# A change to a kernel

A Trainium2 kernel in raw Bass. Each change is traced through the code before it is run; then its result is given, and at the end why.

## The inputs

From the reference program:

~~~python
kernel_name = 'mk_adaln_ffn_d1_seqx_r4_67fd82'
~~~

The reference program's inputs, by name, type and shape:

~~~text
x: float32 [2, 1024, 256]
itok_B_0_7: int32 [2]
L0_cond_wi: float32 [1024, 256]
L0_cond_wo: float32 [256, 1024]
L0_cond_common_wi_a: float32 [16, 256]
L0_cond_common_wi_b: float32 [1024, 16]
L0_cond_common_wo_a: float32 [16, 1024]
L0_cond_common_wo_b: float32 [256, 16]
L0_cond_experts_wi_a: float32 [8, 16, 256]
L0_cond_experts_wi_b: float32 [8, 1024, 16]
L0_cond_experts_wo_a: float32 [8, 16, 1024]
L0_cond_experts_wo_b: float32 [8, 256, 16]
L0_ffn_gate_w: float32 [256, 8]
L0_ffn_w1: float32 [8, 256, 1024]
L0_ffn_b1: float32 [8, 1024]
L0_ffn_w2: float32 [8, 1024, 256]
L0_ffn_b2: float32 [8, 256]
~~~

## The kernel

This version passes the check below. Parts that the changes do not touch are left out, as marked.

~~~python
from contextlib import ExitStack
import concourse.bass as bass
from concourse import mybir
F32 = mybir.dt.float32
F32R = mybir.dt.float32r
BF16 = mybir.dt.bfloat16
I32 = mybir.dt.int32
ALU = mybir.AluOpType
ACT = mybir.ActivationFunctionType
AX_X = mybir.AxisListType.X
P = 128
TOK = 512
ALPHA = 2.0
TOP_K = 2
def build(nc, ids, xT, wiT, woT, lora, gate, w1, w2, b12, outT):
    D, NTOK = xT.shape
    F = wiT.shape[1]
    E = w1.shape[0]
    NB = ids.shape[1]
    KD = D // P
    FB = F // P
    SEQ = NTOK // NB
    NT = SEQ // TOK
    LR = lora.shape[1]
    G = LR // 3
    assert KD == 2 and NT == 2 and NB == 2 and FB == 8 and D == 2 * P
    SETS = FB // 2
    SW = 2 * P
    STAGES = [(0, None), (1, None), (0, 0), (0, 1), (1, 0), (1, 1)]
    NSET = SETS * len(STAGES)
    N_COND = SETS * NB
    def seq_of(q):
        return STAGES[q // SETS][0]
    def pick_of(q):
        return STAGES[q // SETS][1]
    def cond(q):
        return q < N_COND
    GROUP_FIRST = [0, SETS, N_COND, N_COND + TOP_K * SETS]
    GROUP_LAST = [g - 1 for g in GROUP_FIRST[1:]] + [NSET - 1]
    PLAIN = range(N_COND)
    PLAIN_TILES = [(0, 0), (1, 0), (0, 1), (1, 1)]
    SEVEN_TILES = [(0, 0), (1, 1), (1, 0), (0, 1)]
    SEVEN = ["m1", "m6", "m2", "m7", "m5", "m4", "m3"]
    def seven(q):
        return q not in PLAIN
    def tiles(q):
        return SEVEN_TILES if seven(q) else PLAIN_TILES
    def sevens_before(q):
        return sum(seven(n) for n in range(q))
    def ups_before(q):
        return sum(7 if seven(n) else 4 for n in range(q))
    def up_count(q, what):
        return ups_before(q) + (SEVEN.index(what) if seven(q) else what) + 1
    S1, S3, S2, S4 = 4, 5, 6, 7
    T1, T3, T2, T4 = 4, 5, 6, 7
    OPERANDS = {"m1": (0, 0), "m2": (2, 2), "m3": (S4, 3), "m4": (3, T4), "m5": (S1, T1), "m6": (S2, T2),
                "m7": (S3, T3)}
    PRODUCTS = []
# ... lines 59 to 62 left out
    def product_count(side, q):
        return PRODUCTS.index((side, q)) + 1
    TOTAL_AT = {5: 0, 9: 1}
    LOGITS_AT = {5: 0, 10: 1}
    EXP_AT = {5: 0, 11: 1}
    FIRST_AT = {6: 0, 11: 1}
    SECOND_AT = {6: 0, 11: 1}
    MIX_B2_AT = {13: 0, 20: 1}
    READY_SEQ = [1, 0, 1]
    RAW_HI_AT = {1: [(0, 0), (0, 1)], 5: [(1, 0), (1, 1)], 9: [(2, 0)], 10: [(2, 1)]}
    RAW_LO_AT = {2: [(0, 0), (0, 1)], 3: [(0, 2), (0, 3)], 6: [(1, 0), (1, 1), (1, 2), (1, 3)],
                 11: [(2, 0), (2, 1)], 12: [(2, 2), (2, 3)]}
    SUM_AT = {5: [(1, 0), (1, 1), (1, 2), (1, 3)], 9: [(2, 0), (2, 1)], 10: [(2, 2), (2, 3)]}
    SUM_HI_AT = {6: [(1, 0), (1, 1)], 12: [(2, 0)], 13: [(2, 1)]}
    SUM_LO_AT = {7: [(1, 0), (1, 1), (1, 2), (1, 3)], 13: [(2, 0), (2, 1)], 14: [(2, 2), (2, 3)]}
    LORA_HI_AT = {1: [(0, 4)], 2: [(1, 0), (1, 1)], 3: [(1, 2), (1, 3)], 4: [(1, 4)]}
    LORA_LO_AT = {0: [(0, 3), (0, 2)], 1: [(0, 4)], 2: [(1, 0)], 3: [(1, 1), (1, 2)], 4: [(1, 3), (1, 4)]}
    NU, ND = 3, 3
    NLOT = SETS + 1
    LOT = 2 * SW
    WARM_UP = 12
    with ExitStack() as ctx:
        def sb(name, shape, dt=F32):
            return ctx.enter_context(nc.sbuf_tensor(name, shape, dt))
        def sem(name):
            return ctx.enter_context(nc.semaphore(name))
        hid_ps = ctx.enter_context(nc.psum_tensor("hid_ps", [P, 4, TOK], F32))
        out_ps = ctx.enter_context(nc.psum_tensor("out_ps", [P, KD * NT, TOK], F32))
        x_sb = sb("x_sb", [P, KD, NTOK])
        y_sb = sb("y_sb", [P, KD, SEQ])
        zeros = y_sb[:, 0, 0:TOK // 2].bitcast(BF16)
        t_sum = sb("t_sum", [P, 4, TOK])
        act_hi = sb("act_hi", [P, NB, 8, TOK], F32R)
        act_lo = sb("act_lo", [P, NB, 8, TOK], F32R)
        up_raw = sb("up_raw", [P, NU, 8 * P])
        up_hi = sb("up_hi", [P, NU, 8 * P], F32R)
        up_lo = sb("up_lo", [P, NU, 8 * P], F32R)
        down_raw = sb("down_raw", [P, ND, 2 * D])
        down_hi = sb("down_hi", [P, ND, 2 * D], F32R)
# ... lines 102 to 129 left out
        mixed_b2 = sb("mixed_b2", [P, NB, 2, KD])
        chosen = sb("chosen", [P, NB, TOP_K], I32)
        s_zero, s_rank, s_gate, s_out = sem("s_zero"), sem("s_rank"), sem("s_gate"), sem("s_out")
        s_x0 = [sem(f"s_x0{kd}") for kd in range(KD)]
        s_x0b, s_x1 = sem("s_x0b"), sem("s_x1")
        s_lora_first, s_lora_second = sem("s_lora_first"), sem("s_lora_second")
        s_up_raw = [sem(f"s_up_raw{n}") for n in range(NU)]
        s_down_raw = [sem(f"s_down_raw{n}") for n in range(ND)]
# ... lines 138 to 142 left out
        s_r1, s_gelu, s_hid_hi, s_up_hi, s_down_hi, s_y, s_raw_hi, s_sum_hi, s_lhi, s_exp = (
            sem(n) for n in ("s_r1", "s_gelu", "s_hid_hi", "s_up_hi", "s_down_hi", "s_y", "s_raw_hi", "s_sum_hi",
                             "s_lhi", "s_exp"))
        s_x0hi, s_up0hi = sem("s_x0hi"), sem("s_up0hi")
        s_r2, s_r3, s_add, s_hid_lo, s_merge, s_raw_lo, s_sum_lo, s_fin, s_final = (
            sem(n) for n in ("s_r2", "s_r3", "s_add", "s_hid_lo", "s_merge", "s_raw_lo", "s_sum_lo", "s_fin", "s_final"))
        s_up0lo, s_merge0, s_tok = sem("s_up0lo"), sem("s_merge0"), sem("s_tok")
        s_ones, s_term, s_term_hi, s_term_lo = (sem(n) for n in ("s_ones", "s_term", "s_term_hi", "s_term_lo"))
        s_route, s_nmax, s_pick, s_mix, s_b2 = (sem(n) for n in ("s_route", "s_nmax", "s_pick", "s_mix", "s_b2"))
        s_x0lo = [sem(f"s_x0lo{kd}") for kd in range(KD)]
        s_sums, s_up_lo, s_down_lo, s_t = (sem(n) for n in ("s_sums", "s_up_lo", "s_down_lo", "s_t"))
        def f32(ap):
            return ap.bitcast(F32)
        def half(b, t):
            return slice(b * SEQ + t * TOK, b * SEQ + (t + 1) * TOK)
        def block(n, width=P):
            return slice(n * width, (n + 1) * width)
        def up_width(q):
            return 8 * P if seven(q) else 4 * P
        def const_at(b):
            return b * 2 * LOT
        def set_at(b, i):
            return const_at(b) + SW if i == 0 else 2 * NB * LOT + (i - 1) * LOT
        def down_factor_at(b, i):
            return const_at(b) + LOT + SW if i == 0 else set_at(b, i) + SW
        def lot_at(b, lot):
            return const_at(b) + lot * LOT if lot < 2 else 2 * NB * LOT + (lot - 2) * LOT
        def lora_lo(eng, b, lot, n):
            is_a = (n == 0) == (lot == 0)
            rows = slice(G, 2 * G) if is_a else slice(2 * G, 3 * G)
            to = slice(lot_at(b, lot) + n * SW, lot_at(b, lot) + (n + 1) * SW)
            raw = slice(lot * LOT + n * SW, lot * LOT + (n + 1) * SW)
            eng.tensor_tensor(lora_st[rows, to], lora_raw[rows, raw], f32(lora_st[rows, to]), ALU.subtract)\
               .then_inc(s_llo[b][lot], 1)
        LORA_HI = [(0, 1), (0, 0), (0, 3), (0, 2)] + [lot for q in sorted(LORA_HI_AT) for lot in LORA_HI_AT[q]]
        def lots_of(side, q):
            i = q % SETS
            own = i + 1 if i else (0 if side == "u" else 1)
            return sorted({0 if side == "u" else 1, own})
        def load_up(eng, q):
            n, i = q % NU, q % SETS
            eng.dma_start(up_raw[:, n, 0:4 * P].rearrange("p (k f) -> p k f", k=KD),
                          wiT[:, i * SW:(i + 1) * SW].rearrange("(k p) f -> p k f", p=P)).then_inc(s_up_raw[n], 16)
        def load_down(eng, q):
            n, i = q % ND, q % SETS
            eng.dma_start(down_raw[:, n, :].rearrange("p (f d) -> p f d", d=D),
                          woT[i * SW:(i + 1) * SW, :].rearrange("(f p) d -> p f d", p=P)).then_inc(s_down_raw[n], 16)
        def load_x0(eng, kd):
            eng.dma_start(x_sb[:, kd, half(0, 0)], xT[kd * P:(kd + 1) * P, half(0, 0)]).then_inc(s_x0[kd], 16)
        def up_lo_made(q):
            return (s_up0lo, KD) if q == 0 else (s_up_lo, q)
        def x0_low(eng, kd, t):
            eng.wait_ge(s_x0hi, t * KD + kd + 1)
            eng.tensor_tensor(act_lo[:, 0, kd * NT + t, :], x_sb[:, kd, half(0, t)],
                              f32(act_hi[:, 0, kd * NT + t, :]), ALU.subtract).then_inc(s_x0lo[kd], 1)
        def raw_low(eng, p, m):
            b = READY_SEQ[p]
            eng.wait_ge(s_raw_hi, KD * p + m // NT + 1)
            eng.tensor_tensor(act_lo[:, b, m, :], raw_tile(p, m // NT, m % NT), f32(act_hi[:, b, m, :]),
                              ALU.subtract).then_inc(s_raw_lo, 1)
        def sum_low(eng, p, m):
            b = READY_SEQ[p]
            eng.wait_ge(s_sum_hi, 2 * (p - 1) + m // 2 + 1)
            eng.tensor_tensor(act_lo[:, b, 4 + m, :], t_sum[:, m, :], f32(act_hi[:, b, 4 + m, :]),
                              ALU.subtract).then_inc(s_sum_lo, 1)
        def raw_tile(p, kd, t):
            return x_sb[:, kd, half(1, t)] if p == 0 else y_sb[:, kd, t * TOK:(t + 1) * TOK]
        ENDS = [(0, 0), (1, 0), (0, 1), (1, 1)]
        FINAL = [(0, 0, slice(0, TOK)), (1, 0, slice(0, TOK)), (0, 1, slice(0, TOK)),
                 (1, 1, slice(0, TOK // 2)), (1, 1, slice(TOK // 2, TOK))]
        def store_final(eng, n):
            kd, t, cols = FINAL[n]
            at = half(NB - 1, t).start
            eng.wait_ge(s_final, n + 1)
            eng.dma_start(outT[kd * P:(kd + 1) * P, at + cols.start:at + cols.stop],
                          x_sb[:, kd, at + cols.start:at + cols.stop]).then_inc(s_out, 16)
        program = ctx.enter_context(nc.Block())
        @program.sync
        def _(eng):
            def number(ap):
                return eng.value_load(ap, min_val=0, max_val=E - 1)
            def load_lora(b, lot, e):
                if b:
                    eng.wait_ge(s_llo[0][lot], 2)
                cols = block(lot, LOT)
                eng.dma_start(lora_raw[:, cols], lora[bass.ds(e, 1), :, cols].rearrange("e r c -> (e r) c"))\
                   .then_inc(s_lora[b][lot], 16)
            def next_up(q):
                if q >= NU:
                    eng.wait_ge(*up_lo_made(q - NU))
                load_up(eng, q)
            def next_down(q):
                if q >= ND:
                    eng.wait_ge(s_down_lo, q - ND + 1)
                load_down(eng, q)
            e = number(ids[0:1, 0:1])
            eng.dma_start(lora_first[:, :], lora[bass.ds(e, 1), 0:G, 0:LOT].rearrange("e r c -> (e r) c"))\
               .then_inc(s_lora_first, 16)
            eng.dma_start(lora_second[:, :], lora[bass.ds(e, 1), 0:G, 2 * LOT:2 * LOT + SW].rearrange("e r c -> (e r) c"))\
               .then_inc(s_lora_second, 16)
            load_x0(eng, 1)
            next_up(1)
            eng.dma_start(x_sb[:, :, half(0, 1)], xT[:, half(0, 1)].rearrange("(k p) t -> p k t", p=P))\
               .then_inc(s_x0b, 16)
            load_lora(0, 1, e)
            next_down(0)
            load_lora(0, 0, e)
            load_lora(0, 3, e)
            next_up(2)
            load_lora(0, 2, e)
            next_down(1)
            load_lora(0, 4, e)
            eng.dma_start(x_sb[:, :, SEQ:2 * SEQ], xT[:, SEQ:2 * SEQ].rearrange("(k p) t -> p k t", p=P))\
               .then_inc(s_x1, 16)
            next_down(2)
            next_up(3)
# ... lines 259 to 273 left out
            for b in range(NB):
                for k in range(TOP_K):
# ... lines 276 to 279 left out
                    for i in range(SETS):
                        q = N_COND + (TOP_K * b + k) * SETS + i
                        eng.wait_ge(*up_lo_made(q - NU))
                        src = w1[bass.ds(e_bk, 1), :, i * SW:(i + 1) * SW].rearrange("e (k p) f -> p (e k) f", p=P)
                        eng.dma_start(up_raw[:, q % NU, 0:4 * P].rearrange("p (k f) -> p k f", k=KD), src)\
                           .then_inc(s_up_raw[q % NU], 16)
                        eng.wait_ge(s_down_lo, q - ND + 1)
                        src = w2[bass.ds(e_bk, 1), i * SW:(i + 1) * SW, :].rearrange("e (f p) d -> p (e f) d", p=P)
                        eng.dma_start(down_raw[:, q % ND, :].rearrange("p (f d) -> p f d", d=D), src)\
                           .then_inc(s_down_raw[q % ND], 16)
            for n, (kd, t) in enumerate(ENDS):
                eng.wait_ge(s_fin, n + 1)
                eng.dma_start(outT[kd * P:(kd + 1) * P, half(0, t)], x_sb[:, kd, half(0, t)]).then_inc(s_out, 16)
            for n in (0, 2, 4):
                store_final(eng, n)
            eng.wait_ge(s_out, 16 * (len(ENDS) + len(FINAL)))
        @program.gpsimd
        def _(eng):
            for e in range(E):
                ins = eng.memset(rank[:, e:e + 1], float(E - e))
            ins.then_inc(s_rank, 1)
            sums = [0]
            def weight_sums(q):
                w, n = up_raw[:, q % NU, :], q % NU
                eng.wait_ge(s_up_raw[n], 16 * (q // NU + 1))
                eng.tensor_tensor(w[:, block(S3)], w[:, block(0)], w[:, block(1)], ALU.subtract)
                eng.tensor_tensor(w[:, block(S1)], w[:, block(1)], w[:, block(3)], ALU.add).then_inc(s_sums, 1)
                sums[0] += 1
                eng.wait_ge(s_sums, sums[0])
                eng.tensor_tensor(w[:, block(S2)], w[:, block(S1)], w[:, block(0)], ALU.subtract).then_inc(s_sums, 1)
                sums[0] += 1
                eng.wait_ge(s_sums, sums[0])
                eng.tensor_tensor(w[:, block(S4)], w[:, block(2)], w[:, block(S2)], ALU.subtract).then_inc(s_sums, 1)
                sums[0] += 1
            def up_low(q):
                n = q % NU
                eng.wait_ge(s_up_hi, q)
                for at in range(0, up_width(q), 4 * P):
                    cols = slice(at, at + 4 * P)
                    ins = eng.tensor_tensor(up_lo[:, n, cols], up_raw[:, n, cols], f32(up_hi[:, n, cols]), ALU.subtract)
                ins.then_inc(s_up_lo, 1)
            def down_low(q):
                n = q % ND
                eng.wait_ge(s_down_hi, q + 1)
                eng.tensor_tensor(down_lo[:, n, :], down_raw[:, n, :], f32(down_hi[:, n, :]), ALU.subtract)\
                   .then_inc(s_down_lo, 1)
# ... lines 326 to 335 left out
            def token_sums(q):
                for p, m in SUM_AT.get(q, ()):
                    token_sum(p, m)
            def lora_low(b, lot):
                eng.wait_ge(s_lhi, LORA_HI.index((b, lot)) + 1)
                for n in range(2):
                    lora_lo(eng, b, lot, n)
                    eng.wait_ge(s_llo[b][lot], n + 1)
# ... lines 344 to 353 left out
            def term_low(b):
                eng.wait_ge(s_term_hi, b + 1)
                if b:
                    eng.wait_ge(s_logit, b)
                eng.tensor_tensor(term_lo[:, :, :], term[:, :, :], f32(term_hi[:, :, :]), ALU.subtract)\
                   .then_inc(s_term_lo, 1)
            def after(sem_count):
                eng.wait_ge(*sem_count)
            def lora_lows(q):
                for b, lot in LORA_LO_AT.get(q, ()):
                    lora_low(b, lot)
            x0_low(eng, 1, 0)
            up_low(1)
            x0_low(eng, 1, 1)
            after((s_x0lo[1], NT))
            lora_low(0, 1)
            down_low(0)
            after((s_down_lo, 1))
            lora_lows(0)
# ... lines 373 to 407 left out
        def _(eng):
            def x0_high(kd):
                eng.wait_ge(s_x0[kd], 16)
                eng.activation(act_hi[:, 0, kd * NT, :], x_sb[:, kd, half(0, 0)], ACT.Copy).then_inc(s_x0hi, 1)
            def x0b_high(kd):
                eng.wait_ge(s_x0b, 16)
                eng.activation(act_hi[:, 0, kd * NT + 1, :], x_sb[:, kd, half(0, 1)], ACT.Copy).then_inc(s_x0hi, 1)
            def lora_high(b, lot):
                eng.wait_ge(s_lora[b][lot], 16)
                if b and lot >= 2:
                    eng.wait_ge(s_prod, product_count("d", lot - 1))
                eng.activation(lora_st[:, block(0, LOT).start + lot_at(b, lot):lot_at(b, lot) + LOT],
                               lora_raw[:, block(lot, LOT)], ACT.Copy).then_inc(s_lhi, 1)
            def up0_high(kd):
                eng.wait_ge(s_merge0, kd + 1)
                cols = block(kd, SW)
                eng.activation(up_hi[:, 0, cols], up_raw[:, 0, cols], ACT.Copy).then_inc(s_up0hi, 1)
            def up_high(q):
                n = q % NU
                if seven(q):
                    eng.wait_ge(s_sums, 3 * (sevens_before(q) + 1))
                else:
                    eng.wait_ge(s_merge, product_count("u", q))
                if q >= NU:
                    eng.wait_ge(s_up, ups_before(q - NU + 1))
                eng.activation(up_hi[:, n, 0:up_width(q)], up_raw[:, n, 0:up_width(q)], ACT.Copy).then_inc(s_up_hi, 1)
            def down_high(q):
                n = q % ND
                if cond(q):
                    eng.wait_ge(s_merge, product_count("d", q))
                else:
                    eng.wait_ge(s_down_raw[n], 16 * (q // ND + 1))
                if q >= ND:
                    eng.wait_ge(s_down, 4 * (q - ND + 1))
                eng.activation(down_hi[:, n, :], down_raw[:, n, :], ACT.Copy).then_inc(s_down_hi, 1)
            def first_copy(q):
                n = sevens_before(q)
                eng.wait_ge(s_up, up_count(q, "m1"))
                if n:
                    eng.wait_ge(s_r2, n)
                eng.activation(r1_sb[:, :], hid_ps[:, 0, :], ACT.Copy).then_inc(s_r1, 1)
            def tile_ready(q, j):
                if not seven(q):
                    eng.wait_ge(s_up, up_count(q, j))
                elif j == 0:
                    eng.wait_ge(s_up, up_count(q, "m2"))
                else:
                    eng.wait_ge(s_add, 3 * sevens_before(q) + j)
            def gelu(q, j):
                b, k, f = seq_of(q), pick_of(q), 2 * (q % SETS) + tiles(q)[j][0]
                if q % SETS == 0 and j == 0:
                    eng.wait_ge(s_bias[b][k], 16)
                tile_ready(q, j)
                eng.activation(hid_ps[:, j, :], hid_ps[:, j, :], ACT.Gelu, bias=bias_sb[:, b, k, f:f + 1])\
                   .then_inc(s_gelu, 1)
            def hid_high(q, j):
                if q:
                    eng.wait_ge(s_down, 4 * (q - 1) + j + 1)
                if cond(q):
                    tile_ready(q, j)
                    eng.activation(hid_hi[:, j, :], hid_ps[:, j, :], ACT.Relu).then_inc(s_hid_hi, 1)
                else:
                    b, k = seq_of(q), pick_of(q)
                    if q % SETS == 0 and j == 0:
                        eng.wait_ge(s_mix, TOP_K * b + k + 1)
                    eng.wait_ge(s_gelu, 4 * (q - N_COND) + j + 1)
                    eng.activation(hid_hi[:, j, :], hid_ps[:, j, :], ACT.Copy, scale=mix[:, b, k:k + 1])\
                       .then_inc(s_hid_hi, 1)
# ... lines 476 to 484 left out
            def raw_high(p, kd):
                b = READY_SEQ[p]
                if p == 0:
                    eng.wait_ge(s_x1, 16)
                    src = x_sb[:, kd, SEQ:2 * SEQ]
                else:
                    eng.wait_ge(s_y, NT * KD * p)
                    eng.wait_ge(s_up, ups_before(SETS * p))
                    src = y_sb[:, kd, :]
                eng.activation(act_hi[:, b, kd * NT:(kd + 1) * NT, :].rearrange("p t c -> p (t c)"), src, ACT.Copy)\
                   .then_inc(s_raw_hi, 1)
            def sum_high(p, n):
                b = READY_SEQ[p]
                eng.wait_ge(s_t, 4 * (p - 1) + 2 * (n + 1))
                eng.activation(act_hi[:, b, 4 + 2 * n:6 + 2 * n, :], t_sum[:, 2 * n:2 * n + 2, :], ACT.Copy)\
                   .then_inc(s_sum_hi, 1)
            def term_high(b):
                eng.wait_ge(s_term, b + 1)
                if b:
                    eng.wait_ge(s_logit, b)
                eng.activation(term_hi[:, :, :], term[:, :, :], ACT.Copy).then_inc(s_term_hi, 1)
            def router_exp(b):
                eng.wait_ge(s_nmax, b + 1)
                eng.activation(expo[:, :], logit[:, :], ACT.Exp, bias=neg_max[:, 0:1],
                               accum_out=exp_sum[:, 0:1]).then_inc(s_exp, 1)
            def others(q):
                for b, lot in LORA_HI_AT.get(q, ()):
                    lora_high(b, lot)
                for p, kd in RAW_HI_AT.get(q, ()):
                    raw_high(p, kd)
                for p, n in SUM_HI_AT.get(q, ()):
                    sum_high(p, n)
            load_x0(eng, 0)
            load_up(eng, 0)
            x0_high(0)
            x0_high(1)
            up0_high(0)
            up0_high(1)
            up_high(1)
            x0b_high(0)
            x0b_high(1)
            hid_high(0, 0)
            hid_high(0, 1)
            lora_high(0, 1)
            lora_high(0, 0)
            down_high(0)
            hid_high(0, 2)
            lora_high(0, 3)
            for q in range(1, NSET):
                if seven(q):
# ... lines 535 to 579 left out
        def _(eng):
            def three(out, w, a, start, stop, low_ready=None, onto=False):
                (w_h, w_l), (a_h, a_l) = w, a
                eng.matmul(out, w_h, a_h, start=start, stop=False, skip_group_check=onto)
                eng.matmul(out, w_h, a_l, start=False, stop=False, skip_group_check=onto)
                if low_ready:
                    eng.wait_ge(*low_ready)
                return eng.matmul(out, w_l, a_h, start=False, stop=stop, skip_group_check=onto)
            def up_product(q, w, a, bank, start, stop, low_ready=None, onto=False):
                b, n = seq_of(q), q % NU
                return three(hid_ps[:, bank, :], (up_hi[:, n, block(w)], up_lo[:, n, block(w)]),
                             (act_hi[:, b, a, :], act_lo[:, b, a, :]), start, stop, low_ready, onto)
            def bank_free(q, bank):
                if q:
                    eng.wait_ge(s_hid_lo, 4 * (q - 1) + bank + 1)
                if bank == 0 and q - 1 in LOGITS_AT:
                    eng.wait_ge(s_nmax, LOGITS_AT[q - 1] + 1)
                if bank == 3 and 1 <= q < N_COND:
                    eng.wait_ge(s_merge, product_count("d", q))
# ... lines 599 to 608 left out
            def first_low(q):
                return up_lo_made(q)
            def first_pair(t):
                for kd in range(KD):
                    eng.wait_ge(s_x0hi, t * KD + kd + 1)
                    eng.wait_ge(s_up0hi, kd + 1)
                    for f in range(2):
                        w = up_hi[:, 0, block(kd * 2 + f)]
                        eng.matmul(hid_ps[:, 2 * t + f, :], w, act_hi[:, 0, kd * NT + t, :], start=(kd == 0), stop=False)
                    eng.wait_ge(s_x0lo[kd], t + 1)
                    for f in range(2):
                        w = up_hi[:, 0, block(kd * 2 + f)]
                        eng.matmul(hid_ps[:, 2 * t + f, :], w, act_lo[:, 0, kd * NT + t, :], start=False, stop=False)
                for f in range(2):
                    for kd in range(KD):
                        eng.wait_ge(s_up0lo, kd + 1)
                        ins = eng.matmul(hid_ps[:, 2 * t + f, :], up_lo[:, 0, block(kd * 2 + f)],
                                         act_hi[:, 0, kd * NT + t, :], start=False, stop=(kd == KD - 1))
                    ins.then_inc(s_up, 1)
            def plain_tile(q, j):
                f, t = PLAIN_TILES[j]
                bank_free(q, j)
                for kd in range(KD):
                    ins = up_product(q, kd * 2 + f, kd * NT + t, j, kd == 0, kd == KD - 1,
                                     first_low(q) if j + kd == 0 else None)
                ins.then_inc(s_up, 1)
            def one_of_seven(q, what, bank, start):
                if start:
                    bank_free(q, bank)
                up_product(q, *OPERANDS[what], bank, start, True, first_low(q) if what == "m1" else None,
                           onto=not start).then_inc(s_up, 1)
            def down_pair(q, j, kd):
                f, t = tiles(q)[j]
                n, bank = q % ND, kd * NT + t
                cols = slice(f * D + kd * P, f * D + (kd + 1) * P)
                mine = [m for m in range(4) if tiles(q)[m][1] == t]
                return three(out_ps[:, bank, :], (down_hi[:, n, cols], down_lo[:, n, cols]),
                             (hid_hi[:, j, :], hid_lo[:, j, :]), q in GROUP_FIRST and j == mine[0],
                             q in GROUP_LAST and j == mine[1])
            def out_free(q, j):
                g, t = GROUP_FIRST.index(q), tiles(q)[j][1]
                if g == 0:
                    eng.wait_ge(s_merge0, KD)
                    eng.wait_ge(s_merge, product_count("d", 0))
                elif g <= NB:
                    eng.wait_ge(s_y, NT * KD * (g - 1) + KD * (t + 1))
                else:
                    eng.wait_ge(s_fin, KD * (t + 1))
            def down(q, j):
                if q < 0:
                    return
                eng.wait_ge(s_hid_lo, 4 * q + j + 1)
                if j == 0:
                    eng.wait_ge(s_down_lo, q + 1)
                if q in GROUP_FIRST:
                    out_free(q, j)
                for kd in range(KD):
                    ins = down_pair(q, j, kd)
                ins.then_inc(s_down, 1)
            def last_downs():
                q = NSET - 1
                eng.wait_ge(s_down_lo, q + 1)
                for j in (0, 2):
                    eng.wait_ge(s_hid_lo, 4 * q + j + 1)
                    for kd in range(KD):
                        ins = down_pair(q, j, kd)
                        if j == 2:
                            ins.then_inc(s_done, 1)
                for kd in range(KD):
                    for j in (1, 3):
                        if kd == 0:
                            eng.wait_ge(s_hid_lo, 4 * q + j + 1)
                        ins = down_pair(q, j, kd)
                    ins.then_inc(s_done, 1)
            def raw_up_factor(q, *outs):
                eng.wait_ge(s_lora_first, 16)
# ... lines 685 to 711 left out
            def next_up_factor(q):
                if q + 1 < N_COND:
                    eng.wait_ge(s_hid_lo, 4 * q)
                    up_factor(q + 1, hid_ps[:, 3, 0:SW], hid_ps[:, 3, SW:2 * SW])
            def next_down_factor(q):
                if q < N_COND:
                    if q + 1 < N_COND:
                        eng.wait_ge(s_merge, product_count("u", q + 1))
                    else:
                        eng.wait_ge(s_hid_lo, 4 * q)
                    down_factor(q, hid_ps[:, 3, :])
# ... lines 723 to 735 left out
            def warm_up(count):
                for _ in range(count):
                    eng.matmul(hid_ps[:, 0, :], zeros[:, 0:P], zeros, start=True, stop=True)
# ... lines 739 to 782 left out
        def _(eng):
            def lora_low(b, lot):
                eng.wait_ge(s_lhi, LORA_HI.index((b, lot)) + 1)
                for n in range(2):
                    lora_lo(eng, b, lot, n)
            def merge0(kd):
                if kd == 0:
                    eng.wait_ge(s_up_raw[0], 16)
                eng.wait_ge(s_prod0, kd + 1)
                cols = block(kd, SW)
                eng.scalar_tensor_tensor(out=up_raw[:, 0, cols], in0=out_ps[:, kd, 0:SW], scalar=ALPHA,
                                         in1=up_raw[:, 0, cols], op0=ALU.mult, op1=ALU.add).then_inc(s_merge0, 1)
            def up0_low(kd):
                eng.wait_ge(s_up0hi, kd + 1)
                cols = block(kd, SW)
                eng.tensor_tensor(up_lo[:, 0, cols], up_raw[:, 0, cols], f32(up_hi[:, 0, cols]),
                                  ALU.subtract).then_inc(s_up0lo, 1)
            def merge_up(q, bank):
                w = up_raw[:, q % NU, 0:4 * P]
                eng.wait_ge(s_up_raw[q % NU], 16 * (q // NU + 1))
                eng.wait_ge(s_prod, product_count("u", q))
                eng.scalar_tensor_tensor(out=w, in0=bank, scalar=ALPHA, in1=w, op0=ALU.mult, op1=ALU.add)\
                   .then_inc(s_merge, 1)
            def merge_down(q, bank):
                w = down_raw[:, q % ND, :]
                eng.wait_ge(s_down_raw[q % ND], 16 * (q // ND + 1))
                eng.wait_ge(s_prod, product_count("d", q))
                eng.scalar_tensor_tensor(out=w, in0=bank, scalar=ALPHA, in1=w, op0=ALU.mult, op1=ALU.add)\
                   .then_inc(s_merge, 1)
            def hid_low(q, j):
                eng.wait_ge(s_hid_hi, 4 * q + j + 1)
                if cond(q):
                    scalar, op = 0.0, ALU.max
                else:
                    scalar, op = mix[:, seq_of(q), pick_of(q):pick_of(q) + 1], ALU.mult
                eng.scalar_tensor_tensor(out=hid_lo[:, j, :], in0=hid_ps[:, j, :], scalar=scalar,
                                         in1=f32(hid_hi[:, j, :]), op0=op, op1=ALU.subtract).then_inc(s_hid_lo, 1)
            def second_sum(q):
                n = sevens_before(q)
                eng.wait_ge(s_r1, n + 1)
                eng.wait_ge(s_up, up_count(q, "m6"))
                eng.tensor_tensor(r2_sb[:, :], hid_ps[:, 1, :], r1_sb[:, :], ALU.add).then_inc(s_r2, 1)
            def third_sum(q):
                n = sevens_before(q)
                eng.wait_ge(s_r2, n + 1)
                eng.wait_ge(s_up, up_count(q, "m7"))
                eng.tensor_tensor(r3_sb[:, :], hid_ps[:, 2, :], r2_sb[:, :], ALU.add).then_inc(s_r3, 1)
            def tile_sum(q, j):
                n = sevens_before(q)
                if j == 1:
                    eng.wait_ge(s_r3, n + 1)
                eng.wait_ge(s_up, up_count(q, {1: "m5", 2: "m4", 3: "m3"}[j]))
                addend, bank = (r3_sb, 3) if j == 1 else (r2_sb, j)
                eng.tensor_tensor(hid_ps[:, j, :], hid_ps[:, bank, :], addend[:, :], ALU.add).then_inc(s_add, 1)
            def result(b, t):
                q = GROUP_LAST[NB + b]
                eng.wait_ge(s_down, 4 * q + max(j for j in range(4) if tiles(q)[j][1] == t) + 1)
                eng.wait_ge(s_b2, 2 * (b + 1))
                for kd in range(KD):
                    eng.scalar_tensor_tensor(out=x_sb[:, kd, half(b, t)], in0=out_ps[:, kd * NT + t, :],
                                             scalar=mixed_b2[:, b, 1, kd:kd + 1], in1=x_sb[:, kd, half(b, t)],
                                             op0=ALU.add, op1=ALU.add).then_inc(s_fin, 1)
            links = [0]
            def link(ins):
                links[0] += 1
                ins.then_inc(s_route, 1)
                eng.wait_ge(s_route, links[0])
            max1, key1, max2, key2, inv, pair, inv_pair = (small[:, i:i + 1] for i in range(7))
            def router_start(b):
# ... lines 852 to 857 left out
                link(eng.tensor_reduce(max1, logit[:, :], AX_X, ALU.max))
                eng.tensor_scalar(neg_max[:, :], max1, -1.0, None, ALU.mult).then_inc(s_nmax, 1)
            def router_softmax(b):
                eng.wait_ge(s_exp, b + 1)
                link(eng.reciprocal(inv, exp_sum[:, :]))
                link(eng.tensor_scalar(prob[:, :], expo[:, :], inv, None, ALU.mult))
# ... lines 864 to 870 left out
            def router_first(b):
                if b == 0:
                    eng.wait_ge(s_rank, 1)
                pick(b, 0, max1, key1)
            def router_second(b):
                link(eng.tensor_scalar(onehot[:, :], rank[:, :], key1, None, ALU.is_equal))
                link(eng.scalar_tensor_tensor(out=prob[:, :], in0=onehot[:, :], scalar=-2.0, in1=prob[:, :],
                                              op0=ALU.mult, op1=ALU.add))
                pick(b, 1, max2, key2)
            def router_shares(b):
                link(eng.tensor_tensor(pair, max1, max2, ALU.add))
                link(eng.reciprocal(inv_pair, pair))
                eng.tensor_tensor(mix[:, b, 0:1], max1, inv_pair, ALU.mult).then_inc(s_mix, 1)
                eng.tensor_tensor(mix[:, b, 1:2], max2, inv_pair, ALU.mult).then_inc(s_mix, 1)
# ... lines 885 to 894 left out
            def one_low(table, q, n, low):
                for p, m in table.get(q, ())[n:n + 1]:
                    low(eng, p, m)
            eng.memset(zeros, 0.0).then_inc(s_zero, 1)
            eng.wait_ge(s_zero, 1)
            eng.tensor_scalar(ones[:, :], y_sb[:, 0, 0:P], 0.0, 1.0, ALU.mult, ALU.add).then_inc(s_ones, 1)
            x0_low(eng, 0, 0)
            merge0(0)
            merge0(1)
            up0_low(0)
            up0_low(1)
            merge_up(1, out_ps[:, 2, :])
            x0_low(eng, 0, 1)
            hid_low(0, 0)
            hid_low(0, 1)
            lora_low(0, 0)
            merge_down(0, out_ps[:, 3, :])
            hid_low(0, 2)
            for q in range(1, N_COND):
                hid_low(q - 1, 3)
                if q in FIRST_AT:
                    router_softmax(FIRST_AT[q])
# ... lines 917 to 965 left out
                    router_shares(SECOND_AT[q])
            hid_low(NSET - 1, 3)
            for n, (kd, t, cols) in enumerate(FINAL):
                at = half(NB - 1, t).start
                mine = slice(at + cols.start, at + cols.stop)
                eng.wait_ge(s_done, ENDS.index((kd, t)) + 1)
                eng.scalar_tensor_tensor(out=x_sb[:, kd, mine], in0=out_ps[:, kd * NT + t, cols],
                                         scalar=mixed_b2[:, NB - 1, 1, kd:kd + 1], in1=x_sb[:, kd, mine],
                                         op0=ALU.add, op1=ALU.add).then_inc(s_final, 1)
def kernel(**inputs):
    import numpy as np
    import concourse.bacc as bacc
    from concourse.bass_utils import run_bass_kernel_spmd
    a = {name: np.asarray(v) for name, v in inputs.items()}
    x = a["x"]
    NB, S, D = x.shape
    E, _, F = a["L0_ffn_w1"].shape
    SW = 2 * P
    def t(v):
        return np.swapaxes(v, -1, -2)
    def factors(common, own):
        rows = np.concatenate([np.broadcast_to(common, (E,) + common.shape), own], axis=1)
        return np.concatenate([rows] * 3, axis=1)
    up_a = factors(a["L0_cond_common_wi_a"], a["L0_cond_experts_wi_a"])
    up_b = factors(t(a["L0_cond_common_wi_b"]), t(a["L0_cond_experts_wi_b"]))
    down_b = factors(t(a["L0_cond_common_wo_b"]), t(a["L0_cond_experts_wo_b"]))
    down_a = factors(a["L0_cond_common_wo_a"], a["L0_cond_experts_wo_a"])
    lots = [up_a, up_b[:, :, 0:SW], down_b, down_a[:, :, 0:SW]]
    for at in range(SW, F, SW):
        lots += [up_b[:, :, at:at + SW], down_a[:, :, at:at + SW]]
    arrays = {
        "ids": a["itok_B_0_7"].reshape(1, NB),
        "xT": t(x.reshape(NB * S, D)),
        "wiT": t(a["L0_cond_wi"]),
        "woT": t(a["L0_cond_wo"]),
        "lora": np.concatenate(lots, axis=2),
        "gate": a["L0_ffn_gate_w"],
        "w1": a["L0_ffn_w1"],
        "w2": a["L0_ffn_w2"],
        "b12": np.concatenate([t(a["L0_ffn_b1"].reshape(E, F // P, P)), t(a["L0_ffn_b2"].reshape(E, D // P, P))],
                              axis=2),
    }
    nc = bacc.Bacc("TRN2", target_bir_lowering=False, num_devices=1)
    given, args = {}, []
    for name, v in arrays.items():
        v = np.ascontiguousarray(v)
        given[f"in_{name}"] = v
        args.append(nc.dram_tensor(f"in_{name}", v.shape, mybir.dt.from_np(v.dtype), kind="ExternalInput").ap())
    outT = nc.dram_tensor("outT", (D, NB * S), F32, kind="ExternalOutput").ap()
    build(nc, *args, outT)
    r = run_bass_kernel_spmd(nc, [given], core_ids=[0])
    return t(r.results[0]["outT"]).reshape(NB, S, D)
~~~

## The check

Each version is built for the chip and then run in the instruction-level simulator with its race detector on. The run must end, and the outputs must be finite and agree with the reference within bounds. A version can fail by a data race, a semaphore race, a deadlock, NaN or inf, wrong values, a read of memory that it has not written, or a refusal by the build. The simulator fills memory that was never written with NaN and refuses most reads of bytes that still belong to an earlier tile. The race detector takes semaphore waits and drains, with what follows from them, as order. Queue order serves between TensorE's matmuls and transposes, except in the row-tile case below; on another engine it does not order a compute instruction's write after an earlier compute instruction's read, whatever the distance. It also counts as data races, when nothing orders them, two engines on one PSUM bank and 32-partition quadrant, reads included; two matmuls from different row tiles of one tiling mode into one bank and quadrant; and two Pool instructions in which different Q7 cores both read or both write the same 16 partitions, the cores being counted from each operand's start partition. A wait on an engine's compute instruction covers its earlier compute instructions. Most reads of SBUF or PSUM bytes last written under another tensor's name are refused, padding included.

## Change 1, to the kernel above

~~~diff
--- before.py
+++ after.py
@@ -13,8 +13,8 @@
 ALPHA = 2.0
 TOP_K = 2
 def build(nc, ids, xT, wiT, woT, lora, gate, w1, w2, b12, outT):
-    D, NTOK = xT.shape
-    F = wiT.shape[1]
+    D, NTOK = outT.shape
+    F = wiT.shape[0] * 2 * P
     E = w1.shape[0]
     NB = ids.shape[1]
     KD = D // P
@@ -76,7 +76,7 @@
     SUM_HI_AT = {6: [(1, 0), (1, 1)], 12: [(2, 0)], 13: [(2, 1)]}
     SUM_LO_AT = {7: [(1, 0), (1, 1), (1, 2), (1, 3)], 13: [(2, 0), (2, 1)], 14: [(2, 2), (2, 3)]}
     LORA_HI_AT = {1: [(0, 4)], 2: [(1, 0), (1, 1)], 3: [(1, 2), (1, 3)], 4: [(1, 4)]}
-    LORA_LO_AT = {0: [(0, 3), (0, 2)], 1: [(0, 4)], 2: [(1, 0)], 3: [(1, 1), (1, 2)], 4: [(1, 3), (1, 4)]}
+    LORA_LO_AT = {0: [(0, 2)], 1: [(0, 4)], 2: [(1, 0)], 3: [(1, 1), (1, 2)], 4: [(1, 3), (1, 4)]}
     NU, ND = 3, 3
     NLOT = SETS + 1
     LOT = 2 * SW
@@ -88,7 +88,7 @@
             return ctx.enter_context(nc.semaphore(name))
         hid_ps = ctx.enter_context(nc.psum_tensor("hid_ps", [P, 4, TOK], F32))
         out_ps = ctx.enter_context(nc.psum_tensor("out_ps", [P, KD * NT, TOK], F32))
-        x_sb = sb("x_sb", [P, KD, NTOK])
+        x_sb = sb("x_sb", [P, NB, NT, KD, TOK])
         y_sb = sb("y_sb", [P, KD, SEQ])
         zeros = y_sb[:, 0, 0:TOK // 2].bitcast(BF16)
         t_sum = sb("t_sum", [P, 4, TOK])
@@ -149,7 +149,7 @@
         s_up0lo, s_merge0, s_tok = sem("s_up0lo"), sem("s_merge0"), sem("s_tok")
         s_ones, s_term, s_term_hi, s_term_lo = (sem(n) for n in ("s_ones", "s_term", "s_term_hi", "s_term_lo"))
         s_route, s_nmax, s_pick, s_mix, s_b2 = (sem(n) for n in ("s_route", "s_nmax", "s_pick", "s_mix", "s_b2"))
-        s_x0lo = [sem(f"s_x0lo{kd}") for kd in range(KD)]
+        s_x0lo = [[sem(f"s_x0lo{kd}{t}") for t in range(NT)] for kd in range(KD)]
         s_sums, s_up_lo, s_down_lo, s_t = (sem(n) for n in ("s_sums", "s_up_lo", "s_down_lo", "s_t"))
         def f32(ap):
             return ap.bitcast(F32)
@@ -181,20 +181,18 @@
             return sorted({0 if side == "u" else 1, own})
         def load_up(eng, q):
             n, i = q % NU, q % SETS
-            eng.dma_start(up_raw[:, n, 0:4 * P].rearrange("p (k f) -> p k f", k=KD),
-                          wiT[:, i * SW:(i + 1) * SW].rearrange("(k p) f -> p k f", p=P)).then_inc(s_up_raw[n], 16)
+            eng.dma_start(up_raw[:, n, 0:4 * P], wiT[i, :, :]).then_inc(s_up_raw[n], 16)
         def load_down(eng, q):
             n, i = q % ND, q % SETS
-            eng.dma_start(down_raw[:, n, :].rearrange("p (f d) -> p f d", d=D),
-                          woT[i * SW:(i + 1) * SW, :].rearrange("(f p) d -> p f d", p=P)).then_inc(s_down_raw[n], 16)
+            eng.dma_start(down_raw[:, n, :], woT[i, :, :]).then_inc(s_down_raw[n], 16)
         def load_x0(eng, kd):
-            eng.dma_start(x_sb[:, kd, half(0, 0)], xT[kd * P:(kd + 1) * P, half(0, 0)]).then_inc(s_x0[kd], 16)
+            eng.dma_start(x_sb[:, 0, 0, kd, :], xT[0, :, 0, kd, :]).then_inc(s_x0[kd], 16)
         def up_lo_made(q):
             return (s_up0lo, KD) if q == 0 else (s_up_lo, q)
         def x0_low(eng, kd, t):
             eng.wait_ge(s_x0hi, t * KD + kd + 1)
-            eng.tensor_tensor(act_lo[:, 0, kd * NT + t, :], x_sb[:, kd, half(0, t)],
-                              f32(act_hi[:, 0, kd * NT + t, :]), ALU.subtract).then_inc(s_x0lo[kd], 1)
+            eng.tensor_tensor(act_lo[:, 0, kd * NT + t, :], x_sb[:, 0, t, kd, :],
+                              f32(act_hi[:, 0, kd * NT + t, :]), ALU.subtract).then_inc(s_x0lo[kd][t], 1)
         def raw_low(eng, p, m):
             b = READY_SEQ[p]
             eng.wait_ge(s_raw_hi, KD * p + m // NT + 1)
@@ -206,7 +204,7 @@
             eng.tensor_tensor(act_lo[:, b, 4 + m, :], t_sum[:, m, :], f32(act_hi[:, b, 4 + m, :]),
                               ALU.subtract).then_inc(s_sum_lo, 1)
         def raw_tile(p, kd, t):
-            return x_sb[:, kd, half(1, t)] if p == 0 else y_sb[:, kd, t * TOK:(t + 1) * TOK]
+            return x_sb[:, 1, t, kd, :] if p == 0 else y_sb[:, kd, t * TOK:(t + 1) * TOK]
         ENDS = [(0, 0), (1, 0), (0, 1), (1, 1)]
         FINAL = [(0, 0, slice(0, TOK)), (1, 0, slice(0, TOK)), (0, 1, slice(0, TOK)),
                  (1, 1, slice(0, TOK // 2)), (1, 1, slice(TOK // 2, TOK))]
@@ -215,7 +213,7 @@
             at = half(NB - 1, t).start
             eng.wait_ge(s_final, n + 1)
             eng.dma_start(outT[kd * P:(kd + 1) * P, at + cols.start:at + cols.stop],
-                          x_sb[:, kd, at + cols.start:at + cols.stop]).then_inc(s_out, 16)
+                          x_sb[:, NB - 1, t, kd, cols]).then_inc(s_out, 16)
         program = ctx.enter_context(nc.Block())
         @program.sync
         def _(eng):
@@ -240,19 +238,16 @@
                .then_inc(s_lora_first, 16)
             eng.dma_start(lora_second[:, :], lora[bass.ds(e, 1), 0:G, 2 * LOT:2 * LOT + SW].rearrange("e r c -> (e r) c"))\
                .then_inc(s_lora_second, 16)
-            load_x0(eng, 1)
-            next_up(1)
-            eng.dma_start(x_sb[:, :, half(0, 1)], xT[:, half(0, 1)].rearrange("(k p) t -> p k t", p=P))\
-               .then_inc(s_x0b, 16)
+            eng.wait_ge(s_x0[1], 16)
             load_lora(0, 1, e)
+            load_lora(0, 0, e)
             next_down(0)
-            load_lora(0, 0, e)
             load_lora(0, 3, e)
             next_up(2)
             load_lora(0, 2, e)
             next_down(1)
             load_lora(0, 4, e)
-            eng.dma_start(x_sb[:, :, SEQ:2 * SEQ], xT[:, SEQ:2 * SEQ].rearrange("(k p) t -> p k t", p=P))\
+            eng.dma_start(x_sb[:, 1, :, :, :], xT[1, :, :, :, :])\
                .then_inc(s_x1, 16)
             next_down(2)
             next_up(3)
@@ -280,16 +275,14 @@
                     for i in range(SETS):
                         q = N_COND + (TOP_K * b + k) * SETS + i
                         eng.wait_ge(*up_lo_made(q - NU))
-                        src = w1[bass.ds(e_bk, 1), :, i * SW:(i + 1) * SW].rearrange("e (k p) f -> p (e k) f", p=P)
-                        eng.dma_start(up_raw[:, q % NU, 0:4 * P].rearrange("p (k f) -> p k f", k=KD), src)\
-                           .then_inc(s_up_raw[q % NU], 16)
+                        src = w1[bass.ds(e_bk, 1), i, :, :].rearrange("e p c -> (e p) c")
+                        eng.dma_start(up_raw[:, q % NU, 0:4 * P], src).then_inc(s_up_raw[q % NU], 16)
                         eng.wait_ge(s_down_lo, q - ND + 1)
-                        src = w2[bass.ds(e_bk, 1), i * SW:(i + 1) * SW, :].rearrange("e (f p) d -> p (e f) d", p=P)
-                        eng.dma_start(down_raw[:, q % ND, :].rearrange("p (f d) -> p f d", d=D), src)\
-                           .then_inc(s_down_raw[q % ND], 16)
+                        src = w2[bass.ds(e_bk, 1), i, :, :].rearrange("e p c -> (e p) c")
+                        eng.dma_start(down_raw[:, q % ND, :], src).then_inc(s_down_raw[q % ND], 16)
             for n, (kd, t) in enumerate(ENDS):
                 eng.wait_ge(s_fin, n + 1)
-                eng.dma_start(outT[kd * P:(kd + 1) * P, half(0, t)], x_sb[:, kd, half(0, t)]).then_inc(s_out, 16)
+                eng.dma_start(outT[kd * P:(kd + 1) * P, half(0, t)], x_sb[:, 0, t, kd, :]).then_inc(s_out, 16)
             for n in (0, 2, 4):
                 store_final(eng, n)
             eng.wait_ge(s_out, 16 * (len(ENDS) + len(FINAL)))
@@ -362,11 +355,8 @@
             def lora_lows(q):
                 for b, lot in LORA_LO_AT.get(q, ()):
                     lora_low(b, lot)
-            x0_low(eng, 1, 0)
+            x0_low(eng, 0, 0)
             up_low(1)
-            x0_low(eng, 1, 1)
-            after((s_x0lo[1], NT))
-            lora_low(0, 1)
             down_low(0)
             after((s_down_lo, 1))
             lora_lows(0)
@@ -408,10 +398,10 @@
         def _(eng):
             def x0_high(kd):
                 eng.wait_ge(s_x0[kd], 16)
-                eng.activation(act_hi[:, 0, kd * NT, :], x_sb[:, kd, half(0, 0)], ACT.Copy).then_inc(s_x0hi, 1)
+                eng.activation(act_hi[:, 0, kd * NT, :], x_sb[:, 0, 0, kd, :], ACT.Copy).then_inc(s_x0hi, 1)
             def x0b_high(kd):
                 eng.wait_ge(s_x0b, 16)
-                eng.activation(act_hi[:, 0, kd * NT + 1, :], x_sb[:, kd, half(0, 1)], ACT.Copy).then_inc(s_x0hi, 1)
+                eng.activation(act_hi[:, 0, kd * NT + 1, :], x_sb[:, 0, 1, kd, :], ACT.Copy).then_inc(s_x0hi, 1)
             def lora_high(b, lot):
                 eng.wait_ge(s_lora[b][lot], 16)
                 if b and lot >= 2:
@@ -486,13 +476,12 @@
                 b = READY_SEQ[p]
                 if p == 0:
                     eng.wait_ge(s_x1, 16)
-                    src = x_sb[:, kd, SEQ:2 * SEQ]
+                    src = x_sb[:, 1, :, kd, :]
                 else:
                     eng.wait_ge(s_y, NT * KD * p)
                     eng.wait_ge(s_up, ups_before(SETS * p))
-                    src = y_sb[:, kd, :]
-                eng.activation(act_hi[:, b, kd * NT:(kd + 1) * NT, :].rearrange("p t c -> p (t c)"), src, ACT.Copy)\
-                   .then_inc(s_raw_hi, 1)
+                    src = y_sb[:, kd, :].rearrange("p (t c) -> p t c", c=TOK)
+                eng.activation(act_hi[:, b, kd * NT:(kd + 1) * NT, :], src, ACT.Copy).then_inc(s_raw_hi, 1)
             def sum_high(p, n):
                 b = READY_SEQ[p]
                 eng.wait_ge(s_t, 4 * (p - 1) + 2 * (n + 1))
@@ -516,19 +505,22 @@
                     sum_high(p, n)
             load_x0(eng, 0)
             load_up(eng, 0)
+            load_x0(eng, 1)
+            eng.dma_start(x_sb[:, 0, 1, :, :], xT[0, :, 1, :, :]).then_inc(s_x0b, 16)
+            load_up(eng, 1)
             x0_high(0)
             x0_high(1)
             up0_high(0)
             up0_high(1)
-            up_high(1)
             x0b_high(0)
             x0b_high(1)
             hid_high(0, 0)
+            up_high(1)
+            lora_high(0, 1)
             hid_high(0, 1)
-            lora_high(0, 1)
             lora_high(0, 0)
+            hid_high(0, 2)
             down_high(0)
-            hid_high(0, 2)
             lora_high(0, 3)
             for q in range(1, NSET):
                 if seven(q):
@@ -615,7 +607,7 @@
                     for f in range(2):
                         w = up_hi[:, 0, block(kd * 2 + f)]
                         eng.matmul(hid_ps[:, 2 * t + f, :], w, act_hi[:, 0, kd * NT + t, :], start=(kd == 0), stop=False)
-                    eng.wait_ge(s_x0lo[kd], t + 1)
+                    eng.wait_ge(s_x0lo[kd][t], 1)
                     for f in range(2):
                         w = up_hi[:, 0, block(kd * 2 + f)]
                         eng.matmul(hid_ps[:, 2 * t + f, :], w, act_lo[:, 0, kd * NT + t, :], start=False, stop=False)
@@ -637,14 +629,14 @@
                     bank_free(q, bank)
                 up_product(q, *OPERANDS[what], bank, start, True, first_low(q) if what == "m1" else None,
                            onto=not start).then_inc(s_up, 1)
-            def down_pair(q, j, kd):
+            def down_pair(q, j, kd, low_ready=None):
                 f, t = tiles(q)[j]
                 n, bank = q % ND, kd * NT + t
                 cols = slice(f * D + kd * P, f * D + (kd + 1) * P)
                 mine = [m for m in range(4) if tiles(q)[m][1] == t]
                 return three(out_ps[:, bank, :], (down_hi[:, n, cols], down_lo[:, n, cols]),
                              (hid_hi[:, j, :], hid_lo[:, j, :]), q in GROUP_FIRST and j == mine[0],
-                             q in GROUP_LAST and j == mine[1])
+                             q in GROUP_LAST and j == mine[1], low_ready)
             def out_free(q, j):
                 g, t = GROUP_FIRST.index(q), tiles(q)[j][1]
                 if g == 0:
@@ -658,12 +650,10 @@
                 if q < 0:
                     return
                 eng.wait_ge(s_hid_lo, 4 * q + j + 1)
-                if j == 0:
-                    eng.wait_ge(s_down_lo, q + 1)
                 if q in GROUP_FIRST:
                     out_free(q, j)
                 for kd in range(KD):
-                    ins = down_pair(q, j, kd)
+                    ins = down_pair(q, j, kd, (s_down_lo, q + 1) if j + kd == 0 else None)
                 ins.then_inc(s_down, 1)
             def last_downs():
                 q = NSET - 1
@@ -839,8 +829,8 @@
                 eng.wait_ge(s_down, 4 * q + max(j for j in range(4) if tiles(q)[j][1] == t) + 1)
                 eng.wait_ge(s_b2, 2 * (b + 1))
                 for kd in range(KD):
-                    eng.scalar_tensor_tensor(out=x_sb[:, kd, half(b, t)], in0=out_ps[:, kd * NT + t, :],
-                                             scalar=mixed_b2[:, b, 1, kd:kd + 1], in1=x_sb[:, kd, half(b, t)],
+                    eng.scalar_tensor_tensor(out=x_sb[:, b, t, kd, :], in0=out_ps[:, kd * NT + t, :],
+                                             scalar=mixed_b2[:, b, 1, kd:kd + 1], in1=x_sb[:, b, t, kd, :],
                                              op0=ALU.add, op1=ALU.add).then_inc(s_fin, 1)
             links = [0]
             def link(ins):
@@ -898,18 +888,21 @@
             eng.memset(zeros, 0.0).then_inc(s_zero, 1)
             eng.wait_ge(s_zero, 1)
             eng.tensor_scalar(ones[:, :], y_sb[:, 0, 0:P], 0.0, 1.0, ALU.mult, ALU.add).then_inc(s_ones, 1)
-            x0_low(eng, 0, 0)
             merge0(0)
             merge0(1)
+            x0_low(eng, 1, 0)
             up0_low(0)
             up0_low(1)
+            x0_low(eng, 0, 1)
             merge_up(1, out_ps[:, 2, :])
-            x0_low(eng, 0, 1)
+            x0_low(eng, 1, 1)
+            lora_low(0, 1)
             hid_low(0, 0)
+            merge_down(0, out_ps[:, 3, :])
             hid_low(0, 1)
             lora_low(0, 0)
-            merge_down(0, out_ps[:, 3, :])
             hid_low(0, 2)
+            lora_low(0, 3)
             for q in range(1, N_COND):
                 hid_low(q - 1, 3)
                 if q in FIRST_AT:
@@ -966,11 +959,10 @@
                     router_shares(SECOND_AT[q])
             hid_low(NSET - 1, 3)
             for n, (kd, t, cols) in enumerate(FINAL):
-                at = half(NB - 1, t).start
-                mine = slice(at + cols.start, at + cols.stop)
+                x = x_sb[:, NB - 1, t, kd, cols]
                 eng.wait_ge(s_done, ENDS.index((kd, t)) + 1)
-                eng.scalar_tensor_tensor(out=x_sb[:, kd, mine], in0=out_ps[:, kd * NT + t, cols],
-                                         scalar=mixed_b2[:, NB - 1, 1, kd:kd + 1], in1=x_sb[:, kd, mine],
+                eng.scalar_tensor_tensor(out=x, in0=out_ps[:, kd * NT + t, cols],
+                                         scalar=mixed_b2[:, NB - 1, 1, kd:kd + 1], in1=x,
                                          op0=ALU.add, op1=ALU.add).then_inc(s_final, 1)
 def kernel(**inputs):
     import numpy as np
@@ -986,6 +978,12 @@
     def factors(common, own):
         rows = np.concatenate([np.broadcast_to(common, (E,) + common.shape), own], axis=1)
         return np.concatenate([rows] * 3, axis=1)
+    def up_sets(w):
+        w = w.reshape(w.shape[:-2] + (D // P, P, F // SW, SW))
+        return np.moveaxis(w, -2, -4).swapaxes(-3, -2).reshape(w.shape[:-4] + (F // SW, P, D // P * SW))
+    def down_sets(w):
+        w = w.reshape(w.shape[:-2] + (F // SW, SW // P, P, D))
+        return w.swapaxes(-3, -2).reshape(w.shape[:-4] + (F // SW, P, SW // P * D))
     up_a = factors(a["L0_cond_common_wi_a"], a["L0_cond_experts_wi_a"])
     up_b = factors(t(a["L0_cond_common_wi_b"]), t(a["L0_cond_experts_wi_b"]))
     down_b = factors(t(a["L0_cond_common_wo_b"]), t(a["L0_cond_experts_wo_b"]))
@@ -995,13 +993,13 @@
         lots += [up_b[:, :, at:at + SW], down_a[:, :, at:at + SW]]
     arrays = {
         "ids": a["itok_B_0_7"].reshape(1, NB),
-        "xT": t(x.reshape(NB * S, D)),
-        "wiT": t(a["L0_cond_wi"]),
-        "woT": t(a["L0_cond_wo"]),
+        "xT": x.reshape(NB, S // TOK, TOK, D // P, P).transpose(0, 4, 1, 3, 2),
+        "wiT": up_sets(t(a["L0_cond_wi"])),
+        "woT": down_sets(t(a["L0_cond_wo"])),
         "lora": np.concatenate(lots, axis=2),
         "gate": a["L0_ffn_gate_w"],
-        "w1": a["L0_ffn_w1"],
-        "w2": a["L0_ffn_w2"],
+        "w1": up_sets(a["L0_ffn_w1"]),
+        "w2": down_sets(a["L0_ffn_w2"]),
         "b12": np.concatenate([t(a["L0_ffn_b1"].reshape(E, F // P, P)), t(a["L0_ffn_b2"].reshape(E, D // P, P))],
                               axis=2),
     }
~~~

### Trace

1. Hunks, in order.
- `D, NTOK = outT.shape`, `F = wiT.shape[0] * 2 * P`: sources of the shapes.
- `LORA_LO_AT[0]` loses (0, 3).
- `x_sb` becomes [P, NB, NT, KD, TOK].
- `s_x0lo` becomes one semaphore per (kd, t).
- `load_up`, `load_down`, `load_x0`, `x0_low`, `raw_tile` and `store_final` are re-indexed.
- Sync: x0, x0b and up(1) loads go, `wait_ge(s_x0[1], 16)` comes, and lora loads are reordered.
- Sync: expert loads and output stores are re-indexed.
- Pool prologue: `x0_low(0,0)` replaces (1,0) and (1,1); `after((s_x0lo[1], NT))` and `lora_low(0,1)` go.
- Scalar: reads and `raw_high` are re-indexed; three loads are added; prologue is reordered.
- TensorE: `first_pair` uses the new semaphores. `down` moves its `s_down_lo` wait between matmuls.
- Vector: `result` and the final loop are re-indexed; prologue is reordered, gaining `lora_low(0,1)` and (0,3).
- Host: `up_sets`, `down_sets` and a transposed x.

2. Shapes. The code asserts D=256, NT=2, NB=2, FB=8, so SETS=4 and F=1024. `wiT` has first dimension F//SW = 4, and 4·256 = 1024. `outT` is (D, NB*S) = (256, 2048). The two shapes agree with the assert. `w1.shape[0]` is still E, because `up_sets` keeps leading dimensions.

3. `up_sets`: (…, D, F) reshapes to (…, k, p, i, f). `moveaxis(w, -2, -4)` gives (…, i, k, p, f), and the swap gives (…, i, p, k, f). The final reshape uses the reassigned `w.shape[:-4]`, which is () or (E,), giving (…, 4, 128, 512). The column is k*256+f, exactly what the old `"p (k f) -> p k f"` destination held. `down_sets`: (…, i, f, p, d) becomes (…, i, p, f, d), column f*256+d, as `down_pair` reads with `f * D + kd * P`. `w1[bass.ds(e_bk,1), i, :, :].rearrange("e p c -> (e p) c")` is [128, 512], matching `up_raw[:, n, 0:512]`. Weight values stay.

4. x: (NB, 2, 512, 2, 128) transposed by (0,4,1,3,2) is (b, p, t, kd, c). `xT[0, :, 0, kd, :]` is [128, 512], matching `x_sb[:, 0, 0, kd, :]`. `xT[0, :, 1, :, :]` is [128, 2, 512]; `xT[1]` is [128, 2, 2, 512]. Bytes per partition: 8·512·4 = 16384, as 2·2048·4 before. `raw_high` with p=0 reads `x_sb[:, 1, :, kd, :]` = [128, 2, 512], t outermost, into `act_hi[:, b, kd*2:kd*2+2, :]`. For p≥1 the y row is viewed in the same shape. `result`, `ENDS` stores and `FINAL` use [b, t, kd], and `cols` is 0:512, 0:256 or 256:512. Readers and writers match. Any unseen line that touched `x_sb` would have to be unchanged; the printed ones all have five indices.

5. Does moving loads to Scalar lose a guard? `load_up(eng, 1)` fills slot 1 for the first time, where `next_up(1)` took no wait either (1 < NU). x0b and x0[1] fill fresh bytes. `s_x0[1]`, `s_x0b` and `s_up_raw[1]` each get their 16 from this single DMA at this point. Sync's `wait_ge(s_x0[1], 16)` is met by Scalar's third DMA, which has no preceding wait. No cycle can pass through it.

6. `s_x0lo`. Writers: Pool (0,0); Vector (1,0), (0,1), (1,1). With one counter per kd, Pool and Vector would mix on kd=0, so a wait for 1 could be met by either. The split closes this: `wait_ge(s_x0lo[kd][t], 1)` has one producer each. `first_pair(0)` visits [0][0] and [1][0]; `first_pair(1)` visits [0][1] and [1][1].

7. Vector prologue against Scalar. Merge0(0) and (1) need `s_prod0`. `x0_low(1,0)` needs s_x0hi ≥ 2, met by `x0_high(1)`. up0_low needs `s_up0hi`, after merge0. `x0_low(0,1)` needs s_x0hi ≥ 3. Scalar reaches `x0b_high` after up0_high(1), which needs s_merge0 ≥ 2, already given. `merge_up(1)` needs the ("u",1) product. Could TensorE produce that only after `first_pair(1)`, which now needs `x0_low(1,1)` behind the merge? The earlier Vector order also had `merge_up(1)` before `x0_low(0,1)`, needed in the same pair's first half, and it ran; so the product is issued before that point. `x0_low(1,1)` needs 4.

8. `lora_low(0,1)` on Vector needs s_lhi ≥ 1, from Scalar after `hid_high(0,0)` (s_up ≥ 1) and `up_high(1)` (merge_up(1), done). `hid_low(0,0)` needs s_hid_hi ≥ 1. `merge_down(0)` needs the ("d",0) product, with `lots_of("d",0)` = {1}; its low half was just made. The merge now sits before `hid_low(0,1)` and `lora_low(0,0)`. A cycle would need TensorE to wait for s_hid_lo ≥ 2 or lot 0 before that product. The product sits in `out_ps` bank 3, and neither its lot nor its bank asks for these; the TensorE main sequence and part of `down_factor` are left out.

9. The rest: `hid_low(0,1)` needs `hid_high(0,1)` (s_up ≥ 2). `lora_low(0,0)` needs s_lhi ≥ 2; `hid_low(0,2)` needs s_hid_hi ≥ 3. `lora_low(0,3)` needs s_lhi ≥ 3, from Scalar after `down_high(0)`, whose merge_down(0) is earlier on Vector. LORA_HI starts (0,1), (0,0), (0,3), as Scalar issues them.

10. Pool. Removed wait: `after((s_x0lo[1], NT))`, between operands starting at partition 0 and `lora_lo` operands starting at 2G and G. Now x0_low(0,0), up_low(1), down_low(0) all start at 0, and `after((s_down_lo, 1))` waits on the last, covering its predecessors, before `lora_low(0,2)`. That helper still waits after each half. On Vector, lora halves have no Q7 cores; `s_llo[0][lot]` still totals 2 from one engine, so Sync's `wait_ge(s_llo[0][lot], 2)` holds.

11. The moved wait in `down`. Old: s_down_lo ≥ q+1 before any matmul, which covered `down_hi` too, since `down_low` waits s_down_hi ≥ q+1. New: for j=0, kd=0, `w_h` meets `a_h` and `a_l` first, then the wait, then `w_l`. What orders the read of `down_hi` after `down_high(q)`? Printed waits: s_hid_lo ≥ 4q+1, which covers `hid_high(q,0)`. For q=0 Scalar now issues `down_high(0)` after `hid_high(0,2)`, so s_hid_lo ≥ 1, 2 or 3 does not cover it, and `out_free` reaches only merge_down(0).

12. Can another wait cover it? s_hid_lo ≥ 4 covers `hid_high(0,3)`, which follows `down_high(0)` on Scalar. `next_up_factor(1)` waits exactly s_hid_lo ≥ 4, and `bank_free(1,3)` does too. If either precedes `down(0,0)`, the read is ordered. s_llo[0][3] covers it as well, through lora_high(0,3). For sevens, m5 fills bank 3 and waits s_hid_lo ≥ 4q. Where the TensorE loop puts `down(q-1, 0)`, and where Scalar's loop puts `down_high(q)`, is left out. The step ends open: a race if the down comes early, ordered otherwise.

13. WAR on `down_hi`: `down_high(q)` waits s_down ≥ 4(q-2), an increment after both kd. `down_lo` is refilled behind s_down_hi. Both hold with the later wait. `last_downs` keeps its wait first, and `down` passes `low_ready` only on j+kd == 0; later matmuls follow on the TensorE queue.

14. Weighing. Layout, host packing, semaphore split and prologue order close on printed lines. The riskiest access is the first `w_h` matmul in `down`, closed if a bank 3 wait of the next set (`eng.wait_ge(s_hid_lo, 4 * q)`) comes first, which the pipelined structure makes likely. A second, smaller risk is a hidden TensorE wait before the ("d",0) product. The forecast is a pass, with a data race on `down_hi` as the main alternative.

Verdict before the run: it passes the check (chance of passing: 66 in 100).

### Result

The version failed with a data race.

~~~text
RaceCondition: Single-core race (core 0)
READ(down_hi) without proper synchronization with prior op WRITE(down_hi) which is Activation instruction #18, but this READ is only synchronized with Activation instructions through #15.
Prior Instruction I-715 : ACT Activation wait:S[s_merge]>=2 out=[dt.float32r@down_hi_set:[[1536, 128], [1, 512]]] in=[dt.float32@down_raw_set:[[1536, 128], [1, 512]], 0, 1, 0] func=ActivationFunctionType.Copy  update:S[s_down_hi]++1
Current Instruction I-1467 :  PE Matmult wait:S[s_merge]>=2 out=[dt.float32@out_ps_set:[[2048, 128], [1, 512]]] in=[dt.float32r@hid_hi_set:[[2048, 128], [1, 512]], dt.float32r@down_hi_set:[[1536, 128], [1, 128]]] start_tensor_calc=True stop_tensor_calc=False tile_size=(128, 128) tile_position=(0, 0) 
~~~

## Trying a fix

Step 11 found this fault: Matmult I-1467 reads `down_hi` after `s_merge` >= 2, while `down_high(0)`, I-715 and Activation #18, lies beyond the covered #15. The repair must order the first `w_h` read after `s_down_hi` >= q + 1, leaving the `s_down_lo` wait before `w_l`.

~~~diff
--- before.py
+++ after.py
@@ -651,4 +651,6 @@
                     return
                 eng.wait_ge(s_hid_lo, 4 * q + j + 1)
+                if j == 0:
+                    eng.wait_ge(s_down_hi, q + 1)
                 if q in GROUP_FIRST:
                     out_free(q, j)
~~~

Only `down_high` raises `s_down_hi`, once per set and in order, so q + 1 covers every write of that slot. The `s_down_lo` wait two matmuls later already implies this count, so no new deadlock arises. `last_downs` still waits first. The remaining risk is a second race from the reordered prologues, such as on `up_hi` of set 1; coverage through #15 makes that unlikely. Chance of passing: 88 in 100.

The patched version passed the check.

The run confirms that the `s_down_hi` wait closes the reported race and that the prologue orders bring no second failure in the check; the patched version was not run on a chip. The patch cures the fault. It gives up no sound overlap, since the first two matmuls read the `down_hi` that `down_high(q)` writes, and the wait for `down_low(q)` stays late. Putting the `s_down_lo` wait back before the first matmul would also mend it, at the cost of that part of the change.

## Why change 1 failed

A wait covers what its producer had itself waited for. The old `eng.wait_ge(s_down_lo, q + 1)` stood before every matmul of `down(q, 0)` and so protected `down_hi` too. The rule is in the Trainium skill's architecture overview: engines run in parallel and are ordered only through semaphores. A chip can be harmed: the matmul may read weights not yet rounded into `down_hi` (not run).

The trace in hindsight. Step 11 found the exact gap, and step 12 left it open on an unproved cover: `bank_free(1, 3)` or `next_up_factor(1)` with `s_hid_lo` ≥ 4. Step 14 called that order likely because of "the pipelined structure". Nothing printed places either before `down(0, 0)`.

The message shows that this judgement was wrong. A prior `s_hid_lo` ≥ 4 would cover `hid_high(0, 3)`, which Scalar issues after `down_high(0)`, Activation #18. The matmul is synchronized with Activation instructions only through #15, so neither wait stood before it. The placement itself is in left-out lines.

Step 11 also stopped at "`out_free` reaches only merge_down(0)" without noting that `down_high(0)` waits for that very merge, so that wait puts neither the matmul nor `down_high(0)` before the other. Step 14 should have let the removed guard outweigh the guessed one. The second risk it named, a hidden wait before the ("d",0) product, did not appear: the patched version keeps that order and passes.

To carry over. When a wait on a late product is moved past some reads, list every buffer that it covered through its producer's own waits. Each read now ahead of it, here the `down_hi` read, needs some other order after the write: a wait of its own, or one already there that is shown to cover the write.
